# A change to a kernel

A Trainium2 kernel in raw Bass. Each change is traced through the code before it is run; then its result is given, and at the end why.

## The inputs

From the reference program:

~~~python
kernel_name = 'mk_vit_tower_d1_tok_img768_r4_7cfedf'
~~~

The reference program's inputs, by name, type and shape:

~~~text
x: float32 [64, 12, 224, 224]
L0_tok_channel_weights: float32 [12, 192]
L0_attn_w_qkv: float32 [192, 576]
L0_attn_w_proj: float32 [192, 192]
L0_attn_b_proj: float32 [192]
L0_ffn_router_w: float32 [8, 192]
L0_ffn_w1: float32 [8, 192, 768]
L0_ffn_b1: float32 [8, 768]
L0_ffn_w2: float32 [8, 768, 192]
L0_ffn_b2: float32 [8, 192]
~~~

## The kernel

This version passes the check below. Parts that the changes do not touch are left out, as marked.

~~~python
from contextlib import ExitStack
import numpy as np
import concourse.bass as bass
from concourse import mybir
ALU = mybir.AluOpType
ACT = mybir.ActivationFunctionType
F32 = mybir.dt.float32
F32R = mybir.dt.float32r
BF16 = mybir.dt.bfloat16
I32 = mybir.dt.int32
U32 = mybir.dt.uint32
AX = mybir.AxisListType
B, C, IMG, PATCH = 64, 12, 224, 16
G = IMG // PATCH
NTOK = G * G
E = 192
HEADS, HD = 12, 16
NE, FF = 8, 768
EPS = 1e-5
IPS = 4
# ... lines 21 to 27 stand in the diff
HV = HD + 1
NV = HEADS * HV
ATT = E + U
KA = (ATT + 1) // 2
KB = ATT - KA
RES = E + NE
ROW = E + NE + 1
T = 512
TP = T // 128
MC = FF // 128
KH = E // 2
KB1 = E - 128
# ... lines 40 to 48 stand in the diff
TAIL = (TILES - (STEPS - PRO) * TILES_PER_STEP) // TILES_PER_STEP
for _s in range(PRO, STEPS):
    assert 2 * NTOK * IPS * _s - T * (TILES_PER_STEP * (_s - PRO + 1) + 1) > NE * (T - 1)
assert 2 * NTOK * IPS * PRO - T > NE * (T - 1)
# ... lines 53 to 59 stand in the diff
    _C[_n] = (_W, _w)
    _W += _w
CONSTS = _W
def constants():
    c = np.zeros((128, CONSTS), np.float32)
    def put(name, a, rows):
# ... lines 66 to 72 stand in the diff
    put("block", np.kron(np.eye(IPS), np.ones((C, C))), w)
    first = np.zeros((U, NF))
    second = np.zeros((U, NF))
    once = np.ones(NF)
    for i in range(U):
        for k in range(i, U):
            f = FOFF[i] + k - i
            first[i, f] = second[k, f] = 1
            if i == k:
                once[f] = 0.5
    put("self", np.concatenate([first * once, second], 1), U)
    put("selg", np.concatenate([first * once, second, second * once, first], 1), U)
    e00 = np.zeros((U, U))
    e00[0, 0] = 1
    put("e00", e00, U)
    half = np.zeros((NF, NF))
    half[0, 0] = 0.5
    put("half", half, NF)
    wv = np.zeros((U, HEADS, HV))
    wv[0, :, HD] = 1
    put("wvinit", wv, U)
    put("iota", np.tile(np.arange(NE), (128, 1)), 128)
    put("base", np.tile(np.arange(NE) * CAP, (128, 1)), 128)
    t = np.arange(NT)
    put("ids", (t % IPS) * NTOK + (t // IPS) * TOK + np.arange(TOK)[:, None], TOK)
# ... lines 98 to 114 stand in the diff
    b2_d = nc.dram_tensor("b2_d", [NE, 3, E], BF16, kind="Internal").ap()
    with ExitStack() as ctx:
        def sb(name, shape, dt=F32):
            return ctx.enter_context(nc.sbuf_tensor(name, shape, dt))
        def sem(name):
            return ctx.enter_context(nc.semaphore(name))
        ps = ctx.enter_context(nc.psum_tensor("ps", [128, 8, 512], F32))
        cst = sb("cst", [128, CONSTS])
        tri = sb("tri", [TOK, 128], BF16)
        ones = sb("ones", [TOK, 128], BF16)
        mix = cst[0:IPS * C, _C["mixinit"][0]:_C["mixinit"][0] + 2 * IPS * C]
        gram = sb("gram", [C, C + IPS * C])
        cws = sb("cws", [C, E])
        cwc = sb("cwc", [C, E])
        cwT = sb("cwT", [KH, 2, U])
        rts = sb("rts", [NE, E])
        rtT = sb("rtT", [KH, 2, NE])
        small = sb("small", [C, 4])
        smallr = sb("smallr", [NE, 4])
        resA = sb("resA", [KA, RES])
        resB = sb("resB", [KB, RES])
        resT = sb("resT", [KH, 4, KA])
        qk = sb("qk", [HD, 2, HEADS, U])
        amat = sb("amat", [U, HEADS, U])
        afac = sb("afac", [NF, 2, 2, NF])
        atmp = sb("atmp", [NF, 2, NF])
        score = sb("score", [NF, HEADS, NF])
        b2f = sb("b2f", [NE, 2, E])
# ... lines 143 to 151 stand in the diff
        newton = sb("newton", [TOK, 2, NT])
        phi = sb("phi", [TOK, NT, NF])
        gts = sb("gts", [U, IPS, NF])
        phiT = sb("phiT", [NF, NT * TOK])
        gws = sb("gws", [NF, IPS, NV])
        us = sb("us", [NF, HEADS, IPS, HV])
        rden = sb("rden", [TOK, 2, HEADS])
        att = sb("att", [TOK, NT, ATT])
# ... lines 160 to 200 left out
        b2t = sb("b2t", [3, 3, E], BF16)
        xh = sb("xh", [128, 3, T], F32R)
        xl = sb("xl", [128, 3, T], F32R)
        xb = sb("xb", [128, 3, T], F32R)
        hf = sb("hf", [128, 2, T])
        hh = sb("hh", [128, 3, T], F32R)
        hl = sb("hl", [128, 3, T], F32R)
        gmul = sb("gmul", [128, TP, NE])
# ... lines 209 to 214 stand in the diff
            return cst[0:rows, o:o + w]
        d_cst, d_w, d_b2, d_pad = sem("d_cst"), sem("d_w"), sem("d_b2"), sem("d_pad")
        d_x = [sem(f"d_x{i}") for i in range(XSLOTS)]
        d_h1, d_scat, d_add = sem("d_h1"), sem("d_scat"), sem("d_add")
        d_rows = [sem(f"d_rows{i}") for i in range(3)]
# ... lines 220 to 229 stand in the diff
        def given(engine, name, ins):
            ins.then_inc(s_set[engine], 1)
        def set_wait(eng, engine, name):
            eng.wait_ge(s_set[engine], SETUP[engine].index(name) + 1)
        s_dve = sem("dve_step")
        s_dvs = sem("dve_setup")
# ... lines 236 to 243 stand in the diff
        s_gts, s_phTs = sem("moments_copied"), sem("phiT_copied")
        s_gw, s_gws = sem("gw_ready"), sem("gw_copied")
        s_u, s_us = sem("u_ready"), sem("u_copied")
        s_num, s_att = sem("num_ready"), sem("att_ready")
        s_turn, s_tA, s_tB = sem("att_turned"), sem("attT_by_act"), sem("attT_by_dve")
        s_res, s_h1 = sem("residual_ready"), sem("residual_copied")
        s_stored = sem("residual_stored")
        s_gap, s_th, s_norm = sem("gap_ready"), sem("tanh_ready"), sem("rows_normalised")
        s_mask, s_rank = sem("mask_ready"), sem("rank_ready")
        s_slots = sem("slots_ready")
        s_listed = sem("rows_listed")
        s_pick = sem("tile_picked")
        s_free = sem("tile_buffers_free")
        s_xt, s_xa, s_xd = sem("rows_turned"), sem("xT_by_act"), sem("xT_by_dve")
        s_w1h, s_w1l = sem("w1_high_ready"), sem("w1_low_ready")
        s_w2h, s_w2l = sem("w2_high_ready"), sem("w2_low_ready")
        s_h, s_hT, s_hl = sem("hidden_ready"), sem("hidden_gelu"), sem("hidden_low_ready")
        s_n, s_y, s_ys = sem("chunk_added"), sem("y_ready"), sem("y_scaled")
        s_gate = sem("gate_ready")
        s_avail = sem("lists_counted")
        s_waits = sem("waits_passed")
        s_ends = sem("list_ends_ready")
        NUMB, TURN, RESB = (1, 2, 0, 1), (2, 0, 1, 2), (0, 1, 2, 0)
        HB, XB = (3, 4, 5, 3, 5, 4), (4, 3)
        def yout(n):
            return ps[:, 6 + n // 2, (n % 2) * E:(n % 2 + 1) * E]
        def factors(h):
            return ps[0:NF, h % 6, 0:4 * NF].rearrange("p (a b f) -> p b a f", a=2, b=2)
# ... lines 272 to 278 stand in the diff
            for b, names in enumerate(ORDER if with_tiles else [STEP_ALONE]):
                for name in names:
                    before = name[0] == "<"
                    if name[before] in "LJZKMWXNYAF":
                        if with_tiles and name[before] in handlers:
                            handlers[name[before]](j + b - before, b - before,
                                                   *([int(name[before + 1:])] if name[before + 1:] else []))
                    elif name[0] == "P":
                        if with_step and pooling and "P" in handlers:
                            handlers["P"](s, part)
                        part += 1
                    elif with_step:
                        stage, quarter = (name.split(".") + [""])[0:2] if name[0] != "Q" else ("Q", name[1:])
                        if stage in handlers:
                            handlers[stage](s, *([int(quarter)] if quarter else []))
        def schedule(eng, handlers, prime=None, before_tail=None):
            with eng.Fori(0, PRO) as s:
                tiles_do(eng, handlers, s=s, with_tiles=False)
            if prime:
                prime()
            with eng.Fori(PRO, STEPS - 1) as s:
                tiles_do(eng, handlers, s=s, j=(s - PRO) * TILES_PER_STEP)
            s = STEPS - 1
            tiles_do(eng, handlers, s=s, j=(s - PRO) * TILES_PER_STEP, pooling=False)
            if before_tail:
                before_tail()
            with eng.Fori(0, TAIL) as i:
                tiles_do(eng, handlers, j=i * TILES_PER_STEP + (STEPS - PRO) * TILES_PER_STEP, with_step=False)
        def wait_first(eng, signal, value):
            eng.wait_ge(signal, value)
            eng.sem_inc(s_waits, 1)
        block = ctx.enter_context(nc.Block())
        @block.sync
        def _(sp):
# ... lines 313 to 320 stand in the diff
                (resB[E - KA:E - KA + C, 0:E], cw),
                (resB[E - KA + C:KB, 0:E], b_proj.rearrange("(a e) -> a e", a=1)),
                (b2f[:, 0, :], b2), (padi[:], padids),
            ]
            for dst, src in weights:
                sp.dma_start(dst, src).then_inc(d_w, 16)
# ... lines 327 to 333 stand in the diff
            sp.dma_start(out[TOKENS:TOKENS + T].rearrange("(p n) c -> p n c", n=TP),
                         pad[:, :, 0:E]).then_inc(d_pad, 16)
            set_wait(sp, "dve", "b2")
            sp.dma_start(b2_d, b2s[:]).then_inc(d_b2, 16)
# ... lines 338 to 345 stand in the diff
                wait_first(sp, s_pick, j + 1)
                e = sp.value_load(seli[0:1, buf, 0:1], min_val=0, max_val=NE - 1)
                row = sp.value_load(seli[0:1, buf, 1:2], min_val=0, max_val=IDLE)
                sp.wait_ge(s_free, j + 1)
                sp.wait_ge(s_listed, listed)
                w = d_rows[buf]
                sp.dma_start(xr[:, buf], rows_d[bass.ds(row, T)]
                             .rearrange("(p n) c -> p n c", n=TP)).then_inc(w, 16)
                sp.dma_start(b1s[:, buf], b1[bass.ds(e, 1)]
                             .rearrange("b p m -> p (b m)")).then_inc(w, 16)
                sp.dma_start(b2t[:, buf], b2_d[bass.ds(e, 1)]
                             .rearrange("b k c -> k (b c)")).then_inc(w, 16)
            def load_w1(j, buf, first=False):
                e = sp.value_load(seli[0:1, buf, 0:1], min_val=0, max_val=NE - 1)
                if not first:
                    sp.wait_ge(s_w1l, 2 * j)
                for dst, src in ((w1r[:, 0], w1[bass.ds(e, 1), 0:128]), (w1r[0:KB1, 1], w1[bass.ds(e, 1), 128:E]),
                                 (w1r[KB1:128, 1], w1[bass.ds(e, 1), 128:E])):
                    sp.dma_start(dst, src.rearrange("b p f -> p (b f)")).then_inc(d_w1, 16)
            def load_w2(j, buf, first=False):
                e = sp.value_load(seli[0:1, buf, 0:1], min_val=0, max_val=NE - 1)
                if not first:
                    sp.wait_ge(s_w2l, 2 * j)
                sp.dma_start(w2r[:], w2[bass.ds(e, 1)].rearrange("b (m p) f -> p (b m) f", p=128)).then_inc(d_w2, 16)
            listed = [None]
            steps_left = [True]
            def L(j, b):
                load_rows(j + 2, (b + 2) % 3, listed[0])
            def J(j, b):
                load_w1(j + 2, (b + 2) % 3)
            def K(j, b):
                load_w2(j + 1, (b + 1) % 3)
            def S10(s):
                sp.wait_ge(s_h1, s * IPS + IPS)
                for hf in range(2):
                    sp.dma_start(outv[bass.ds(s * IPS, IPS), :, hf].rearrange("b p e -> p b e"),
                                 h1s[:, hf * IPS:(hf + 1) * IPS, 0:E]).then_inc(d_h1, 16)
            handlers = {"P": P, "L": L, "J": J, "K": K, "S10": S10}
# ... lines 384 to 386 left out
            load_w1(0, 0, first=True)
            load_w2(0, 0, first=True)
# ... lines 389 to 393 left out
            steps_left[0] = False
# ... lines 395 to 398 left out
            for e in range(NE):
                end = sp.value_load(endi[0:1, e:e + 1], min_val=e * CAP,
                                    max_val=e * CAP + TOKENS)
                sp.dma_start(rows_d[bass.ds(end, T)].rearrange("(p n) c -> p n c", n=TP), pad[:]).then_inc(d_pad, 16)
# ... lines 403 to 411 left out
        @block.gpsimd
        def _(pool):
# ... lines 414 to 416 left out
            given("pool", "zeros", nc.gpsimd.memset(pad[:], 0.0))
# ... lines 418 to 421 left out
            nc.gpsimd.memset(cwT[:, :, 0:1], 0.0)
            given("pool", "fills", nc.gpsimd.memset(rstd1[:], 1.0))
            pool.wait_ge(d_w, 16 * 9)
            set_wait(pool, "pool", "zeros")
            given("pool", "pad", nc.gpsimd.tensor_copy(pad[:, :, ROW - 1:ROW].bitcast(I32), padi[:].unsqueeze(2)))
            def Q(s, q):
# ... lines 428 to 430 left out
                for t in (2 * q, 2 * q + 1):
                    for k in range(2):
                        pool.indirect_dma_start(
                            rows_d, bass.IndirectOffsetOnAxis(ap=sloti[:, k * NT + t:k * NT + t + 1], axis=0),
# ... lines 435 to 440 left out
            def A(j, b):
                wait_first(pool, s_ys, j * TP + 2 * TP)
                for n in range(TP):
                    pool.indirect_dma_start(
                        out, bass.IndirectOffsetOnAxis(ap=xr[:, b, n, ROW - 1:ROW].bitcast(I32), axis=0),
                        ys[:, b, n, :], None, compute_op=ALU.add).then_inc(d_add, 16)
            def F(j, b):
                pool.wait_ge(d_add, j * (16 * TP) + 2 * 16 * TP)
                pool.sem_inc(s_free, 1)
            def W(j, b, q):
# ... lines 451 to 454 left out
            def Z(j, b, q):
# ... lines 456 to 458 left out
            def prime():
                wait_first(pool, d_pad, 32)
                for n in range(TP):
                    pool.indirect_dma_start(
                        out, bass.IndirectOffsetOnAxis(ap=padi[:, n:n + 1], axis=0),
                        pad[:, n, 0:E], None, compute_op=ALU.add).then_inc(d_add, 16)
                W(-1, -1, 0)
                W(-1, -1, 1)
                Z(-1, -1, 0)
            schedule(pool, {"Q": Q, "A": A, "F": F, "W": W, "Z": Z}, prime=prime)
            F(TILES - 1, TILES - 1)
        @block.scalar
        def _(act):
            copy = nc.scalar.copy
            act.sem_inc(s_ys, TP)
            act.sem_inc(s_hT, 1)
            set_wait(act, "pe", "turned")
            turned = ps[0:KH, 1, 0:4 * KA].rearrange("p (a k) -> p a k", a=4)
            copy(resT[:, 0:2, :], turned[:, 0:2, :])
            given("act", "resT", copy(resT[:, 2:4, 0:KB], turned[:, 2:4, 0:KB]))
            set_wait(act, "pe", "logits")
            copy(resA[:, E:RES], ps[0:KA, 3, 0:NE])
            given("act", "logits", copy(resB[:, E:RES], ps[0:KB, 3, NE:2 * NE]))
            set_wait(act, "pe", "values")
            given("act", "values", copy(wv3[:, :, 0:HD], ps[0:U, 4, 0:E].rearrange("p (h d) -> p h d", h=HEADS)))
            set_wait(act, "pe", "qk")
            given("act", "qk", copy(qk[:].rearrange("p a h u -> p (a h u)"), ps[0:HD, 5, 0:2 * HEADS * U]))
            set_wait(act, "pe", "bmat")
            given("act", "bmat", copy(bmat.rearrange("p (a b) f -> p a (b f)", b=2), ps[0:U, 0:6, 0:4 * NF]))
            for h in range(HEADS):
                set_wait(act, "pe", f"factors{h}")
# ... lines 490 to 499 stand in the diff
                act.wait_ge(s_phT, s + 1)
                copy(phiT[:].rearrange("p (a b) -> p a b", a=2), ps[0:NF, 1:3, 0:IPS * TOK]).then_inc(s_phTs, 1)
            def S4(s):
                act.wait_ge(s_gw, s + 1)
                copy(gws[:].rearrange("p (a b) v -> p a (b v)", a=2), ps[0:NF, 0:2, 0:2 * NV]).then_inc(s_gws, 1)
            def S5(s):
                act.wait_ge(s_u, s + 1)
                hh = HEADS // 2
                w = hh * IPS * HV
                copy(us[:, 0:hh].rearrange("p h i v -> p (h i v)"), ps[0:NF, 2, 0:w])
                copy(us[:, hh:HEADS].rearrange("p h i v -> p (h i v)"), ps[0:NF, 0, 0:w]).then_inc(s_us, 1)
            def S7(s, g):
                act.wait_ge(s_turn, s * 4 + 2 * g + 1)
                copy(attA[:, g * IPS * TOK:(g + 1) * IPS * TOK],
                     ps[0:KA, TURN[2 * g], 0:IPS * TOK]).then_inc(s_tA, 1)
            def S8(s, q):
# ... lines 516 to 518 left out
                copy(h1s[:, 2 * q:2 * q + 2, :],
# ... lines 520 to 529 left out
            def M(j, b, m):
# ... lines 531 to 533 left out
                for dst in (hh[:, m % 3, :], hf[:, m % 2, :]):
                    last = nc.scalar.activation(dst, ps[:, HB[m], :], ACT.Gelu, bias=b1s[:, b, m:m + 1])
                last.then_inc(s_hT, 1)
            def W(j, b, q, first=False):
                cols = slice(q * FF // 2, (q + 1) * FF // 2)
                if not first:
# ... lines 540 to 542 left out
                copy(w1h[:, :, cols], w1r[:, :, cols]).then_inc(s_w1h, 1)
            def Z(j, b, q, first=False):
# ... lines 545 to 547 left out
                if not first:
                    act.wait_ge(s_n, nj * MC + 3 * q)
                copy(w2h[:, 3 * q:3 * q + 3], w2r[:, 3 * q:3 * q + 3]).then_inc(s_w2h, 1)
            def X(j, b, q):
                nb = (b + 1) % 3
                act.wait_ge(s_xt, j * 2 + q + 3)
                if q == 0:
                    copy(xh[:, nb], ps[:, XB[0], :]).then_inc(s_xa, 1)
                else:
                    copy(xb[KB1:128, nb], ps[KB1:128, XB[1], :]).then_inc(s_xa, 1)
            def Y(j, b):
                act.wait_ge(s_gate, j + 1)
                for i in range(TP):
                    if i == 0:
                        act.wait_ge(s_y, j + 1)
                    elif i == 2:
                        act.wait_ge(s_n, j * MC + MC + 3)
                    nc.scalar.activation(ys[:, b, i, :], yout(i), ACT.Copy,
                                         scale=gate[:, b, i:i + 1]).then_inc(s_ys, 1)
            def prime():
                W(-1, -1, 0, first=True)
                W(-1, -1, 1, first=True)
# ... lines 570 to 576 stand in the diff
            mm = nc.tensor.matmul
            ident = const("ident")
            pe.sem_inc(s_n, 3)
            def turn(dst, src):
                n = src.shape[0]
                return nc.tensor.transpose(dst, src, ident[0:n, 0:n])
            set_wait(pe, "dve", "router")
            for hf in range(2):
                cols = slice(hf * KH, (hf + 1) * KH)
                turn(ps[0:KH, 0, hf * C:(hf + 1) * C], cwc[:, cols])
                turn(ps[0:KH, 0, 64 + hf * NE:64 + (hf + 1) * NE], rts[:, cols])
                turn(ps[0:KH, 1, hf * KA:hf * KA + KA], resA[:, cols])
                last = turn(ps[0:KH, 1, (2 + hf) * KA:(2 + hf) * KA + KB], resB[:, cols])
            given("pe", "turned", last)
            set_wait(pe, "pool", "fills")
            set_wait(pe, "dve", "cwT")
            for hf in range(2):
                last = mm(ps[0:C, 2, 0:C], cwT[:, hf, 1:U], cwT[:, hf, 1:U], start=hf == 0, stop=hf == 1)
            given("pe", "gram", last)
            set_wait(pe, "dve", "gram")
            given("pe", "wide", mm(ps[0:C, 2, 64:64 + IPS * C], gram[:, 0:C], const("spread", C),
                                   start=True, stop=True))
# ... lines 599 to 604 stand in the diff
                for hf in range(2):
                    last = mm(ps[0:k, 3, r * NE:(r + 1) * NE], resT[:, 2 * r + hf, 0:k], rtT[:, hf, :],
                              start=hf == 0, stop=hf == 1)
            given("pe", "logits", last)
            for hf in range(2):
                last = mm(ps[0:U, 4, 0:E], cwT[:, hf, :], wqkv[:, hf, 2 * E:3 * E], start=hf == 0, stop=hf == 1)
            given("pe", "values", last)
            for a in range(2):
                for h in range(HEADS):
                    o = (a * HEADS + h) * U
                    for hf in range(2):
                        last = mm(ps[0:HD, 5, o:o + U], wqkv[:, hf, a * E + h * HD:a * E + (h + 1) * HD],
# ... lines 617 to 622 stand in the diff
            set_wait(pe, "dve", "amat")
            for h in range(HEADS):
                last = mm(ps[0:U, h // 2, (h % 2) * 2 * NF:(h % 2 + 1) * 2 * NF], amat[:, h, :],
                          const("self", U), start=True, stop=True)
            given("pe", "bmat", last)
            set_wait(pe, "act", "bmat")
            selg = const("selg", U)
            for h in range(HEADS):
                if h >= 6:
                    set_wait(pe, "dve", f"score{h - 6}")
                for k in range(4):
                    last = mm(ps[0:NF, h % 6, k * NF:(k + 1) * NF], selg[:, k * NF:(k + 1) * NF],
                              bmat[:, h, (k % 2) * NF:(k % 2 + 1) * NF], start=True, stop=True)
# ... lines 636 to 653 stand in the diff
                for i in range(IPS):
                    for hf in range(2):
                        t = hf * IPS + i
                        last = mm(ps[0:U, 0, i * NF:(i + 1) * NF], phi[:, t, 0:U], phi[:, t, :],
                                  start=hf == 0, stop=hf == 1)
                last.then_inc(s_g, 1)
                for t in range(NT):
                    last = turn(ps[0:NF, 1 + t // IPS, (t % IPS) * TOK:(t % IPS + 1) * TOK], phi[:, t, :])
                last.then_inc(s_phT, 1)
            def S4(s):
                pe.wait_ge(s_gts, s + 1)
                pe.wait_ge(s_phTs, s + 1)
                for i in range(IPS):
                    last = mm(ps[0:NF, i // 2, (i % 2) * NV:(i % 2 + 1) * NV], gts[:, i, :],
                              const("wvinit", U), start=True, stop=True)
                last.then_inc(s_gw, 1)
            def S5(s):
                pe.wait_ge(s_gws, s + 1)
                for h in range(HEADS):
                    w = IPS * HV
                    bank, o = (2, h) if h < HEADS // 2 else (0, h - HEADS // 2)
                    last = mm(ps[0:NF, bank, o * w:(o + 1) * w].rearrange("p (i v) -> p i v", i=IPS),
                              score[:, h, :], gws[:, :, h * HV:(h + 1) * HV], start=True, stop=True)
                last.then_inc(s_u, 1)
            def S6(s, q):
# ... lines 679 to 682 left out
                for t in (2 * q, 2 * q + 1):
                    last = mm(ps[0:TOK, NUMB[q], (t % 2) * NV:(t % 2 + 1) * NV],
# ... lines 685 to 687 left out
            def S7(s, g):
# ... lines 689 to 696 left out
            def S8(s, q):
# ... lines 698 to 701 left out
                for t in (2 * q, 2 * q + 1):
                    o = ps[0:TOK, RESB[q], (t % 2) * RES:(t % 2 + 1) * RES]
                    mm(o, attA[:, t * TOK:(t + 1) * TOK], resA[:], start=True, stop=False)
                    last = mm(o, attB[:, t * TOK:(t + 1) * TOK], resB[:], start=False, stop=True)
                last.then_inc(s_res, 1)
            def S9(s):
                pe.wait_ge(s_mask, s + 1)
                w = (NT + 1) * NE
                mm(ps[:, 2, 0:w], tri[:], mask[:], start=True, stop=False)
                for k in range(1, NT + 1):
                    last = mm(ps[:, 2, k * NE:w], ones[:], mask[:, 0:w - k * NE], start=False, stop=k == NT)
                last.then_inc(s_rank, 1)
            def M(j, b, m):
# ... lines 715 to 727 left out
                for i, (w, r) in enumerate(parts):
                    last = mm(ps[:, HB[m], :], w, r, start=i == 0, stop=i == len(parts) - 1)
                last.then_inc(s_h, 1)
            def X(j, b, q, first=False):
# ... lines 732 to 734 left out
                if not first:
# ... lines 736 to 739 left out
            def N(j, b, m):
                if m % 3 == 0:
                    pe.wait_ge(s_w2l, j * 2 + 1 + m // 3)
                for n in range(TP):
                    cols = slice(n * 128, (n + 1) * 128)
                    if m == 0 and n % 2 == 0:
                        pe.wait_ge(s_ys, j * TP + n + 2)
                        mm(ps[:, 6 + n // 2, 0:2 * E].rearrange("p (a e) -> p a e", a=2), ones[0:3, :],
                           b2t[:, b, :].unsqueeze(1).to_broadcast([3, 2, E]), start=True, stop=False)
                    if n == 0:
                        pe.wait_ge(s_hl, j * MC + m + 3)
                    mm(yout(n), hh[:, m % 3, cols], w2h[:, m, :], start=False, stop=False)
                    mm(yout(n), hh[:, m % 3, cols], w2l[:, m, :], start=False, stop=False)
                    last = mm(yout(n), hl[:, m % 3, cols], w2h[:, m, :], start=False,
                              stop=m == MC - 1 and n % 2 == 1)
                    if m == MC - 1 and n == 1:
                        last.then_inc(s_y, 1)
                last.then_inc(s_n, 1)
# ... lines 758 to 764 stand in the diff
            V = nc.vector
            links = {"step": 45, "pick": 9, "gate": 1}
            own_sem = {"step": s_dve, "pick": s_dvp, "gate": s_dvg}
            pos_ = {k: 0 for k in links}
            def mark(ins, kind="step"):
                pos_[kind] += 1
                return ins.then_inc(own_sem[kind], 1)
            def own(i, kind="step", alone=False):
                wait = wait_first if alone else type(dve).wait_ge
                wait(dve, own_sem[kind], i * links[kind] + pos_[kind])
# ... lines 775 to 788 stand in the diff
                n_set[0] += 1
# ... lines 790 to 795 stand in the diff
            given("dve", "copies", V.tensor_copy(tri[:], const("tri", TOK)))
            dve.wait_ge(d_w, 16 * 9)
            link(V.tensor_reduce(small[:, 0:1], cws[:], AX.X, ALU.add))
            link(V.tensor_scalar(small[:, 1:2], small[:, 0:1], -1.0 / E, None, ALU.mult))
            given("dve", "cwc", V.tensor_scalar(cwc[:], cws[:], small[:, 1:2], None, ALU.add))
            link(V.tensor_reduce(smallr[:, 0:1], rts[:], AX.X, ALU.add))
            link(V.tensor_scalar(smallr[:, 1:2], smallr[:, 0:1], -1.0 / E, None, ALU.mult))
            given("dve", "router", V.tensor_scalar(rts[:], rts[:], smallr[:, 1:2], None, ALU.add))
            set_wait(dve, "pe", "turned")
            given("dve", "cwT", V.tensor_copy(cwT[:, :, 1:U], ps[0:KH, 0, 0:2 * C].rearrange("p (a c) -> p a c", a=2)))
            given("dve", "rtT", V.tensor_copy(rtT[:], ps[0:KH, 0, 64:64 + 2 * NE].rearrange("p (a c) -> p a c", a=2)))
            set_wait(dve, "pe", "gram")
            given("dve", "gram", V.tensor_scalar(gram[:, 0:C], ps[0:C, 2, 0:C], 1.0 / E, None, ALU.mult))
            set_wait(dve, "pe", "wide")
            given("dve", "wide", V.tensor_copy(gram[:, C:C + IPS * C], ps[0:C, 2, 64:64 + IPS * C]))
# ... lines 811 to 816 stand in the diff
                in1=const("e00", U).unsqueeze(1).to_broadcast([U, HEADS, U]), op0=ALU.mult, op1=ALU.add))
            set_wait(dve, "pool", "fills")
            for h in range(HEADS):
                for p in range(PARTS * h // HEADS, PARTS * (h + 1) // HEADS):
                    P(-1, p, first=True)
                set_wait(dve, "act", f"factors{h}")
                if h:
                    set_wait(dve, "dve", f"score{h - 1}")
                link(V.tensor_tensor(atmp[:], factors(h)[:, 0], afac[:, h % 2], ALU.mult))
                given("dve", f"score{h}", V.tensor_tensor(score[:, h, :], atmp[:, 0], atmp[:, 1], ALU.add))
            set_wait(dve, "dve", f"score{HEADS - 1}")
            given("dve", "score", V.tensor_scalar(score[0:1, :, 0:1], score[0:1, :, 0:1], 0.5, None, ALU.add))
# ... lines 829 to 832 left out
            given("dve", "b2", V.tensor_copy(b2s[:, 2], b2f[:, 0]))
            def inverse_root(s, y, v):
                mark(V.tensor_scalar(y.bitcast(I32), v.bitcast(I32), -0.5, float(0x5f3759df), ALU.mult, ALU.add))
                own(s)
                for _ in range(3):
                    mark(V.tensor_tensor(newton[:, 0], y, y, ALU.mult))
                    own(s)
                    mark(V.scalar_tensor_tensor(out=newton[:, 1], in0=newton[:, 0], scalar=-0.5, in1=v,
                                                op0=ALU.mult, op1=ALU.mult))
                    own(s)
                    mark(V.scalar_tensor_tensor(out=y, in0=newton[:, 1], scalar=1.5, in1=y,
                                                op0=ALU.add, op1=ALU.mult))
                    own(s)
            att_ch = att[:, :, E:E + C]
            def S2(s):
                dve.wait_ge(s_mix, s + 1)
                mixed = ps[0:TOK, 1, 0:192].rearrange("p (a b c) -> p a b c", a=2, b=2 * IPS)
                att4 = att_ch.rearrange("p (a b) c -> p a b c", a=2)
                mark(V.tensor_copy(att4, mixed[:, :, 0:IPS]))
                own(s)
                mark(V.tensor_tensor(prod[:].rearrange("p (a b) c -> p a b c", a=2), att4, mixed[:, :, IPS:2 * IPS],
                                     ALU.mult))
                own(s)
                mark(V.tensor_reduce(var1[:], prod[:], AX.X, ALU.add))
                own(s)
                mark(V.tensor_scalar(var1[:], var1[:], EPS, None, ALU.add))
                own(s)
                inverse_root(s, rstd1[:], var1[:])
                mark(V.tensor_tensor(phi[:, :, 1:U], att_ch, bc(rstd1[:], C), ALU.mult))
                own(s)
                for i in range(1, U):
                    last = V.tensor_tensor(phi[:, :, FOFF[i]:FOFF[i] + U - i], phi[:, :, i:U],
                                           phi[:, :, i:i + 1].to_broadcast([TOK, NT, U - i]), ALU.mult)
                last.then_inc(s_phi, 1)
            def S6(s, q):
# ... lines 868 to 871 left out
                mark(V.reciprocal(rden[:].unsqueeze(3), num[:, :, :, HD:HV]))
                own(s)
                V.tensor_tensor(att[:, 2 * q:2 * q + 2, 0:E].rearrange("p a (h d) -> p a h d", h=HEADS),
                                num[:, :, :, 0:HD], bc(rden[:], HD), ALU.mult).then_inc(s_att, 1)
            def S7(s, g):
# ... lines 877 to 879 left out
            def S8(s, q):
# ... lines 881 to 885 left out
            def S10(s):
# ... lines 887 to 892 left out
                V.tensor_scalar(var2[:].unsqueeze(2), mv[:, :, 1:2], EPS, None, ALU.add)
                V.tensor_tensor(gap[:].unsqueeze(2), top[:, :, 0:1], top[:, :, 1:2], ALU.subtract)
                mark(V.tensor_copy(idxf[:].rearrange("p k t -> p t k"), topi[:, :, 0:2]))
                own(s)
                mark(V.tensor_tensor(hot[:], bc(idxf[:].rearrange("p k t -> p (k t)"), NE),
                                     const("iota", TOK).unsqueeze(1).to_broadcast([TOK, 2 * NT, NE]), ALU.is_equal))
# ... lines 899 to 901 left out
            def R(s):
                inverse_root(s, rstd2[:], var2[:])
                V.scalar_tensor_tensor(out=shift2[:].unsqueeze(2), in0=mv[:, :, 0:1], scalar=-1.0,
                                       in1=rstd2[:].unsqueeze(2), op0=ALU.mult, op1=ALU.mult)
                V.tensor_tensor(gap[:], gap[:], rstd2[:], ALU.mult).then_inc(s_gap, 1)
            def S11(s):
                dve.wait_ge(s_listed, s + 1)
                mark(V.tensor_copy(rows[:, :, ROW - 1:ROW].bitcast(I32), ids[:].unsqueeze(2)))
                own(s)
                mark(V.tensor_scalar(ids[:], ids[:], float(IPS * NTOK), None, ALU.add))
                dve.wait_ge(s_th, s + 1)
                V.tensor_scalar(gk[:, 0], th[:], 0.5, 0.5, ALU.mult, ALU.add)
                mark(V.tensor_scalar(gk[:, 1], th[:], -0.5, 0.5, ALU.mult, ALU.add))
                own(s)
                mark(V.tensor_tensor(hotw[:], hot[:], bc(gk[:].rearrange("p k t -> p (k t)"), NE), ALU.mult))
                own(s)
                mark(V.tensor_tensor(rows[:, :, E:E + NE], hotw[:, 0:NT, :], hotw[:, NT:2 * NT, :], ALU.add))
            def S9(s):
                dve.wait_ge(s_rank, s + 1)
                own(s)
                mark(V.tensor_tensor(pos[:].rearrange("p (t e) -> p t e", t=NT),
                                ps[0:TOK, 2, 0:NT * NE].rearrange("p (t e) -> p t e", t=NT),
                                base[0:TOK].unsqueeze(1).to_broadcast([TOK, NT, NE]), ALU.add))
# ... lines 925 to 927 left out
                mark(V.tensor_tensor(hotw[:].rearrange("p (k t) e -> p k (t e)", k=2),
                                     hot[:].rearrange("p (k t) e -> p k (t e)", k=2),
                                     pos[:].unsqueeze(1).to_broadcast([TOK, 2, NT * NE]), ALU.mult))
# ... lines 931 to 939 left out
            def S1(s):
                pos_["step"] = 0
                if primed:
                    count_rows(s - PRO + 2)
            def L(j, b):
# ... lines 945 to 954 left out
                then(V.tensor_scalar(hotE[:, nb], const("iota"), pick[:, 0:1], None, ALU.is_equal))
                then(V.tensor_tensor(tmpE[:], hotE[:, nb], cons[:], ALU.mult))
                V.tensor_reduce(pick[:, 2:3], tmpE[:], AX.X, ALU.add)
                then(V.scalar_tensor_tensor(out=cons[:], in0=hotE[:, nb], scalar=float(T), in1=cons[:],
                                            op0=ALU.mult, op1=ALU.add))
                then(V.tensor_scalar(pick[:, 3:4], pick[:, 2:3], -1.0, float(IDLE), ALU.mult, ALU.add))
                then(V.scalar_tensor_tensor(out=pick[:, 4:5], in0=pick[:, 3:4], scalar=pick[:, 1:2],
                                            in1=pick[:, 2:3], op0=ALU.mult, op1=ALU.add))
# ... lines 963 to 965 left out
            def X(j, b, q, first=False):
                nb = (b + 1) % 3
                if q == 0:
# ... lines 969 to 971 left out
                    if not first:
                        dve.wait_ge(s_gate, j + 1)
                    mark(V.tensor_tensor(gmul[:], xr[:, nb, :, E:E + NE],
                                         hotE[:, nb].unsqueeze(1).to_broadcast([128, TP, NE]), ALU.mult), "gate")
# ... lines 976 to 982 left out
            def M(j, b, m):
                dve.wait_ge(s_hT, j * MC + m + 2)
                V.tensor_tensor(hl[:, m % 3, :], hf[:, m % 2, :], hh[:, m % 3, :].bitcast(F32),
                                ALU.subtract).then_inc(s_hl, 1)
            def prime():
                primed.append(True)
                count_rows(1)
                L(-2, -2)
                L(-1, -1)
                X(-1, -1, 0, first=True)
# ... lines 993 to 996 left out
            schedule(dve, {"P": P, "S1": S1, "S2": S2, "S6": S6, "S7": S7, "S8": S8, "S10": S10, "R": R,
                           "S11": S11, "S9": S9, "L": L, "M": M, "X": X},
# ... lines 999 to 1002 left out
def kernel(**inputs):
# ... lines 1004 to 1007 left out
    def give(name, a):
        arrays[name] = np.ascontiguousarray(a)
        args.append(nc.dram_tensor(name, arrays[name].shape, mybir.dt.from_np(arrays[name].dtype),
                                   kind="ExternalInput").ap())
    for name in _INS:
        a = np.asarray(inputs[name])
# ... lines 1014 to 1021 left out
    return got[:TOKENS].reshape(B, NTOK, E)
~~~

## The check

Each version is built for the chip and then run in the instruction-level simulator with its race detector on. The run must end, and the outputs must be finite and agree with the reference within bounds. A version can fail by a data race, a semaphore race, a deadlock, NaN or inf, wrong values, a read of memory that it has not written, or a refusal by the build. The simulator fills memory that was never written with NaN and refuses most reads of bytes that still belong to an earlier tile.

## Change 1, to the kernel above

~~~diff
--- before.py
+++ after.py
@@ -21,7 +21,9 @@
 STEPS = B // IPS
 TOK = NTOK // 2
 NT = 2 * IPS
-ROWP = IMG // 2
+BC = 8
+ROWP = BC * G
+COLS = PATCH * IMG
 U = C + 1
 NF = U * (U + 1) // 2
 FOFF = [sum(U - a for a in range(i)) for i in range(U)]
@@ -40,9 +42,10 @@
 TOKENS = B * NTOK
 CAP = TOKENS + T
 IDLE = NE * CAP
-CHUNKS = 2 * IPS
-XSLOTS = 4
-CH = C // 2
+CHUNKS = IPS * C // BC
+XSLOTS = 3
+HALVES = 2
+JH = G // HALVES
 TILES_PER_STEP = 3
 PRO = 4
 TILES = 57
@@ -53,7 +56,7 @@
 assert TILES * T > 2 * TOKENS + NE * (T - 1)
 _C = {}
 _W = 0
-for _n, _w in (("ident", 128), ("rowsel", G), ("mixinit", 2 * IPS * C), ("spread", IPS * C), ("block", IPS * C),
+for _n, _w in (("ident", 128), ("rowof", G), ("mixinit", 2 * IPS * C), ("spread", IPS * C), ("block", IPS * C),
                ("self", 2 * NF), ("selg", 4 * NF),
                ("e00", U), ("half", NF), ("wvinit", NV), ("iota", NE), ("base", NE), ("ids", NT),
                ("tri", 128)):
@@ -66,7 +69,7 @@
         o, w = _C[name]
         c[:rows, o:o + w] = np.asarray(a, np.float32).reshape(rows, w)
     put("ident", np.eye(128), 128)
-    put("rowsel", np.arange(ROWP)[:, None] // (PATCH // 2) == np.arange(G), ROWP)
+    put("rowof", np.arange(ROWP)[:, None] % G == np.arange(G), ROWP)
     w = IPS * C
     put("mixinit", np.eye(w, 2 * w), w)
     put("spread", np.tile(np.eye(C), (1, IPS)), C)
@@ -98,17 +101,17 @@
     put("tri", np.arange(TOK)[:, None] < np.where(np.arange(128) < TOK, np.arange(128), 0), TOK)
     pad = np.arange(TOKENS, TOKENS + T, dtype=np.int32).reshape(128, TP)
     return c, pad
-STEP_ALONE = ("S1 S2 S3 S4 " + 21 * "P " + "S5 S6.0 S6.1 S6.2 S6.3 P P P P S7.0 S7.1 P P P P P P S8.0 P S8.1 P S8.2 P S8.3 P S10 "
-              "R P P V.0 V.1 V.2 V.3 S11 P P S9 P P P P P P P P P Q0 Q1 Q2 Q3").split()
+STEP_ALONE = ("S1 S2 S3 S4 P P P P P S5 S6.0 S6.1 S6.2 S6.3 P S7.0 S7.1 P S8.0 S8.1 S8.2 S8.3 P S10 "
+              "R P V.0 V.1 V.2 V.3 S11 P S9 P P Q0 Q1 Q2 Q3").split()
 ORDER = [
-    """S1 P P P P M0 P P M1 P Z1 K S2 M2 P P N0 M3 P P W0 X0 P <F N1 P S3 M4 L X1 P P N2 P S4 M5 P W1 J N3 Z0 P P S5
+    """S1 P M0 M1 Z1 K S2 M2 P N0 M3 W0 X0 P <F N1 S3 M4 L X1 N2 P S4 M5 W1 J N3 Z0 S5
        P""".split(),
-    """M0 P S6.0 <N4 P M1 <N5 P <Y Z1 <A S6.1 P K M2 S6.2 P N0 P M3 P S6.3 W0 S7.0 X0 P N1 S7.1 <F P M4 L P S8.0 X1 P P
-       N2 S8.1 P M5 P S8.2 W1 J N3 P S8.3 Z0 P P S10""".split(),
-    """M0 P <N4 R M1 <N5 P <Y Z1 <A K V.0 S11 M2 P S9 P N0 V.1 M3 V.2 W0 P <F X0 N1 V.3 P M4 Q0 P X1 P N2 Q1 M5 N3 N4 N5
-       Y L W1 Z0 Q2 J P P P Q3 A""".split(),
+    """M0 S6.0 <N4 M1 <N5 <Y Z1 <A S6.1 P K M2 S6.2 N0 M3 S6.3 W0 S7.0 X0 P N1 S7.1 <F M4 L S8.0 X1 P
+       N2 S8.1 M5 S8.2 W1 J N3 S8.3 Z0 P S10""".split(),
+    """M0 <N4 R M1 <N5 <Y Z1 <A K V.0 S11 M2 P S9 N0 V.1 M3 V.2 W0 <F X0 N1 V.3 M4 Q0 P X1 N2 Q1 M5 N3 N4 N5
+       Y L W1 Z0 Q2 J P Q3 A""".split(),
 ]
-PARTS = IPS * C
+PARTS = CHUNKS * HALVES
 assert STEP_ALONE.count("P") == sum(o.count("P") for o in ORDER) == PARTS
 def vit_layer(nc, x, cw, w_qkv, w_proj, b_proj, router, w1, b1, w2, b2, consts, padids, out):
     rows_d = nc.dram_tensor("rows_d", [IDLE + T, ROW], F32, kind="Internal").ap()
@@ -143,9 +146,10 @@
         b2s = sb("b2s", [NE, 3, E], BF16)
         pad = sb("pad", [128, TP, ROW])
         padi = sb("padi", [128, TP], I32)
-        xbuf = sb("xbuf", [ROWP, XSLOTS, CH, 2 * IMG])
-        red = sb("red", [ROWP, IPS, C, G])
-        pT = sb("pT", [IPS * C, G, G])
+        xbuf = sb("xbuf", [ROWP, XSLOTS, COLS])
+        red = sb("red", [ROWP, CHUNKS, G])
+        placed = sb("placed", [ROWP, CHUNKS, G, G])
+        mixk = sb("mixk", [ROWP, CHUNKS, 2 * IPS * C])
         prod = sb("prod", [TOK, NT, C])
         var1 = sb("var1", [TOK, NT])
         rstd1 = sb("rstd1", [TOK, NT])
@@ -209,6 +213,7 @@
         gate = sb("gate", [128, 3, TP])
         ys = sb("ys", [128, 3, TP, E])
         bmat = ys[0:U].rearrange("p a n e -> p (a n e)")[:, 0:HEADS * 2 * NF].rearrange("p (h f) -> p h f", h=HEADS)
+        repeat = placed[0:IPS * C].rearrange("p k i j -> p (k i j)")[:, 0:CHUNKS * ROWP]
         wqkv = w1r[0:KH].rearrange("p a f -> p (a f)")[:, 0:2 * 3 * E].rearrange("p (a f) -> p a f", a=2)
         def const(name, rows=128):
             o, w = _C[name]
@@ -220,10 +225,10 @@
         d_w1, d_w2 = sem("d_w1"), sem("d_w2")
         SETUP = {
             "pool": ["zeros", "fills", "pad"],
-            "dve": ["copies", "cwc", "router", "cwT", "rtT", "gram", "wide", "mix", "amat"]
+            "dve": ["copies", "cwc", "router", "cwT", "rtT", "gram", "wide", "mix", "mixk", "amat"]
                    + [f"score{h}" for h in range(HEADS)] + ["score", "b2"],
             "act": ["resT", "logits", "values", "qk", "bmat"] + [f"factors{h}" for h in range(HEADS)],
-            "pe": ["turned", "gram", "wide", "blocks", "logits", "values", "qk", "amat", "bmat"]
+            "pe": ["turned", "gram", "wide", "blocks", "mixk", "logits", "values", "qk", "amat", "bmat"]
                   + [f"factors{h}" for h in range(HEADS)],
         }
         s_set = {e: sem(f"set_{e}") for e in SETUP}
@@ -236,8 +241,7 @@
         s_dvp = sem("dve_pick")
         s_dvg = sem("dve_gate")
         s_pooled = sem("pooled")
-        s_psum1 = sem("rows_summed")
-        s_pT = sem("pT_ready")
+        s_placed = sem("pooled_placed")
         s_mix = sem("mix_ready")
         s_phi = sem("phi_ready")
         s_g, s_phT = sem("moments_ready"), sem("phiT_turned")
@@ -272,7 +276,7 @@
         def tile_landed(j, buf):
             return (j - buf) * 16 + 48
         wv3 = const("wvinit", U).rearrange("p (h v) -> p h v", h=HEADS)
-        xv = x.rearrange("b c (p r) w -> b p c (r w)", r=2)
+        xv = x.rearrange("b c (i r) w -> (b c i) (r w)", r=PATCH)
         outv = out[0:TOKENS].rearrange("(b h p) e -> b p h e", h=2, p=TOK)
         def tiles_do(eng, handlers, s=None, j=None, with_tiles=True, with_step=True, pooling=True):
             part = 0
@@ -313,8 +317,7 @@
             sp.dma_start(cst[:], consts).then_inc(d_cst, 16)
             def load_chunk(s, k):
                 sp.dma_start(xbuf[:, k % XSLOTS],
-                             xv[bass.ds(s * IPS + k // 2, 1), :, CH * (k % 2):CH * (k % 2) + CH]
-                             .rearrange("b p c w -> p (b c) w")).then_inc(d_x[k % XSLOTS], 16)
+                             xv[bass.ds(s * (CHUNKS * ROWP) + k * ROWP, ROWP)]).then_inc(d_x[k % XSLOTS], 16)
             weights = [
                 (cws[:], cw), (wqkv, w_qkv.rearrange("(h p) f -> p h f", p=KH)), (rts[:], router),
                 (resA[:, 0:E], w_proj[0:KA]), (resB[0:E - KA, 0:E], w_proj[KA:E]),
@@ -327,7 +330,7 @@
             for k in range(XSLOTS):
                 load_chunk(0, k)
             for k in range(CHUNKS):
-                sp.wait_ge(s_pooled, CH * (k + 1))
+                sp.wait_ge(s_pooled, HALVES * (k + 1))
                 load_chunk((k + XSLOTS) // CHUNKS, (k + XSLOTS) % CHUNKS)
             set_wait(sp, "pool", "pad")
             sp.dma_start(rows_d[IDLE:IDLE + T].rearrange("(p n) c -> p n c", n=TP), pad[:]).then_inc(d_pad, 16)
@@ -338,8 +341,8 @@
             sp.wait_ge(d_b2, 16)
             sp.wait_ge(d_pad, 32)
             def P(s, p):
-                k = p // CH + XSLOTS
-                if p % CH == CH - 1 and (k < CHUNKS or steps_left[0]):
+                k = p // HALVES + XSLOTS
+                if p % HALVES == HALVES - 1 and (k < CHUNKS or steps_left[0]):
                     sp.wait_ge(s_pooled, s * PARTS + PARTS + p + 1)
                     load_chunk(s + 1 + k // CHUNKS, k % CHUNKS)
             def load_rows(j, buf, listed):
@@ -490,10 +493,6 @@
                 if h >= 2:
                     set_wait(act, "dve", f"score{h - 2}")
                 given("act", f"factors{h}", copy(afac[:, h % 2], factors(h)[:, 1]))
-            def S1(s):
-                act.wait_ge(s_psum1, s + 1)
-                copy(pT[:].rearrange("p i j -> p j i"),
-                     ps[0:IPS * C, 0, 0:NTOK].rearrange("p (j i) -> p j i", j=G)).then_inc(s_pT, 1)
             def S3(s):
                 act.wait_ge(s_g, s + 1)
                 copy(gts[:].rearrange("p i f -> p (i f)"), ps[0:U, 0, 0:IPS * NF]).then_inc(s_gts, 1)
@@ -570,7 +569,7 @@
                 X(-1, -1, 0)
                 X(-1, -1, 1)
                 Z(-1, -1, 0, first=True)
-            schedule(act, {"S1": S1, "S3": S3, "S4": S4, "S5": S5, "S7": S7, "S8": S8, "V": V, "M": M, "W": W, "Z": Z,
+            schedule(act, {"S3": S3, "S4": S4, "S5": S5, "S7": S7, "S8": S8, "V": V, "M": M, "W": W, "Z": Z,
                            "X": X, "Y": Y}, prime=prime)
         @block.tensor
         def _(pe):
@@ -599,6 +598,12 @@
             set_wait(pe, "dve", "wide")
             given("pe", "blocks", mm(ps[0:IPS * C, 2, 128:128 + IPS * C], const("spread", C), gram[:, C:C + IPS * C],
                                      start=True, stop=True))
+            set_wait(pe, "dve", "mix")
+            for k in range(CHUNKS):
+                last = mm(ps[0:ROWP, 6 + k // 3, (k % 3) * 2 * IPS * C:(k % 3 + 1) * 2 * IPS * C],
+                          repeat[:, k * ROWP:(k + 1) * ROWP], mix,
+                          start=True, stop=True)
+            given("pe", "mixk", last)
             set_wait(pe, "dve", "rtT")
             set_wait(pe, "act", "resT")
             for r, k in ((0, KA), (1, KB)):
@@ -617,6 +622,7 @@
                                   cwT[:, hf, :], start=hf == 0, stop=hf == 1)
             given("pe", "qk", last)
             set_wait(pe, "act", "qk")
+            set_wait(pe, "dve", "mixk")
             for h in range(HEADS):
                 last = mm(ps[0:U, 6, h * U:(h + 1) * U], qk[:, 0, h, :], qk[:, 1, h, :], start=True, stop=True)
             given("pe", "amat", last)
@@ -636,18 +642,12 @@
                 given("pe", f"factors{h}", last)
             set_wait(pe, "dve", "b2")
             def S1(s):
-                pe.wait_ge(s_pooled, s * PARTS + PARTS)
-                lhs = red[:].rearrange("p i c j -> p (i c) j")
-                for jj in range(G):
-                    last = mm(ps[0:IPS * C, 0, jj * G:(jj + 1) * G], lhs[:, :, jj], const("rowsel", ROWP),
-                              start=True, stop=True)
-                last.then_inc(s_psum1, 1)
-            def S2(s):
-                pe.wait_ge(s_pT, s + 1)
+                pe.wait_ge(s_placed, s * 2 + 2)
                 for hf in range(2):
-                    last = mm(ps[0:TOK, 1, hf * 96:(hf + 1) * 96],
-                              pT[:, hf * G // 2:(hf + 1) * G // 2, :].rearrange("p i j -> p (i j)"), mix,
-                              start=True, stop=True)
+                    for k in range(CHUNKS):
+                        last = mm(ps[0:TOK, 1, hf * 96:(hf + 1) * 96],
+                                  placed[:, k, hf * G // 2:(hf + 1) * G // 2, :].rearrange("p i j -> p (i j)"),
+                                  mixk[:, k], start=k == 0, stop=k == CHUNKS - 1)
                 last.then_inc(s_mix, 1)
             def S3(s):
                 pe.wait_ge(s_phi, s + 1)
@@ -758,7 +758,7 @@
             def prime():
                 X(-1, -1, 0, first=True)
                 X(-1, -1, 1, first=True)
-            schedule(pe, {"S1": S1, "S2": S2, "S3": S3, "S4": S4, "S5": S5, "S6": S6, "S7": S7, "S8": S8,
+            schedule(pe, {"S1": S1, "S3": S3, "S4": S4, "S5": S5, "S6": S6, "S7": S7, "S8": S8,
                           "S9": S9, "M": M, "X": X, "N": N}, prime=prime)
         @block.vector
         def _(dve):
@@ -775,14 +775,22 @@
             def bc(ap, n):
                 return ap.unsqueeze(len(ap.shape)).to_broadcast(list(ap.shape) + [n])
             def P(s, p, first=False):
-                k, c = p // CH, p % CH
-                if p == 0 and not first:
-                    dve.wait_ge(s_psum1, s + 1)
-                if c == 0:
+                k, h = p // HALVES, p % HALVES
+                if h == 0:
                     dve.wait_ge(d_x[k % XSLOTS], (s + 1) * (16 * CHUNKS // XSLOTS) + 16 * (k // XSLOTS) + 16)
-                V.tensor_reduce(red[:, k // 2, CH * (k % 2) + c, :],
-                                xbuf[:, k % XSLOTS, c, :].rearrange("p (r j w) -> p j r w", r=2, j=G),
+                V.tensor_reduce(red[:, k, JH * h:JH * h + JH],
+                                xbuf[:, k % XSLOTS].rearrange("p (r j w) -> p j r w", r=PATCH, j=G)[:, JH * h:JH * h + JH],
                                 AX.XY, ALU.add).then_inc(s_pooled, 1)
+                if p % (PARTS // 2) == PARTS // 2 - 1:
+                    q = p // (PARTS // 2)
+                    n = CHUNKS // 2
+                    dve.wait_ge(s_pooled, (s + 1) * PARTS + p + 1)
+                    if not first:
+                        dve.wait_ge(s_mix, s + 1)
+                    V.tensor_tensor(placed[:, n * q:n * q + n],
+                                    red[:, n * q:n * q + n].unsqueeze(2).to_broadcast([ROWP, n, G, G]),
+                                    const("rowof", ROWP).unsqueeze(1).unsqueeze(3).to_broadcast([ROWP, n, G, G]),
+                                    ALU.mult).then_inc(s_placed, 1)
             dve.sem_inc(s_hl, 2)
             n_set = [0]
             def link(ins):
@@ -790,6 +798,8 @@
                 ins.then_inc(s_dvs, 1)
                 dve.wait_ge(s_dvs, n_set[0])
             dve.wait_ge(d_cst, 16)
+            V.tensor_copy(repeat.rearrange("p (c i) -> p c i", i=G),
+                          const("ident", IPS * C)[:, 0:IPS * C].unsqueeze(2).to_broadcast([IPS * C, IPS * C, G]))
             V.tensor_copy(base[:], const("base"))
             V.tensor_copy(cons[:], const("base"))
             V.tensor_copy(ids[:], const("ids", TOK))
@@ -811,6 +821,9 @@
             set_wait(dve, "pe", "blocks")
             given("dve", "mix", V.tensor_tensor(mix[:, IPS * C:2 * IPS * C], ps[0:IPS * C, 2, 128:128 + IPS * C],
                                                 const("block", IPS * C), ALU.mult))
+            set_wait(dve, "pe", "mixk")
+            given("dve", "mixk", V.tensor_copy(mixk[:].rearrange("p (a k) n -> p a (k n)", a=2),
+                                               ps[0:ROWP, 6:8, 0:3 * 2 * IPS * C]))
             set_wait(dve, "pe", "amat")
             given("dve", "amat", V.scalar_tensor_tensor(
                 out=amat[:], in0=ps[0:U, 6, 0:HEADS * U].rearrange("p (h u) -> p h u", h=HEADS), scalar=HD ** -0.5,
~~~

### Trace

**Step 1, the diff in order.**
- Constants: `BC=8`, `ROWP=112`, `COLS=3584`, `CHUNKS=6`, `XSLOTS=3`, `HALVES=2`, `JH=7`; constant `rowof` replaces `rowsel` at the same width.
- `STEP_ALONE`, `ORDER`, `PARTS`: fewer `P` entries.
- SBUF: `xbuf` and `red` reshaped, `pT` gone, `placed` and `mixk` new, `repeat` aliases `placed`.
- `SETUP`: `mixk` for dve and pe. Semaphores `s_psum1` and `s_pT` go, `s_placed` comes.
- SP: `xv`, `load_chunk`, pooled waits.
- ACT: `S1` removed.
- PE: `mixk` matmuls in banks 6 and 7; wait before `amat`; `S1` writes bank 1; `S2` removed.
- DVE: new `P`, the fill of `repeat`, the copy to `mixk`.

**Step 2, part counts.** Does the assert hold? `STEP_ALONE` has 5 after S4, then one each after S6.3, S7.1, S8.3, R and S11, then 2: 12. `ORDER` has 5 (before M0, before N0, after X0, after N2, at the end), 4 (after S6.1, X0, X1, Z0) and 3 (after M2, Q0, J): 12. `PARTS` = 6·2 = 12. In setup, `PARTS*h//HEADS` gives exactly one part per head.

**Step 3, input rows.** `xv` merges (b c i) and (r w), both contiguous, into 10752 rows of 3584. One step covers 4·12·14 = 672 rows, which is 6·112. Row p of chunk k holds image-channel k·8 + p//14 and patch row p%14. `rowof` uses `% G`, which matches. The reduce views 3584 as (16, 14, 16) and takes 7 values of j, reducing r and w, with three free dims, as many as before. Output `red[:, k, 7h:7h+7]` has 7 elements, and both halves fill 14.

**Step 4, slot semaphores.** Each slot gets two loads a step, so 32. For s=-1: k=0 waits 16 and k=3 waits 32 on slot 0. For s=0: k=0 waits 48. On SP, the first loads are chunks 0 to 2; then k=0 waits `s_pooled` ≥ 2 and loads (0,3), and k=3 waits 8 and loads (1,0), ending at (1,2). In `P(0,1)`: k=3, wait 12+2 = 14, load (1,3) into slot 0, whose previous content, chunk (1,0), is parts 13 and 14. `P(0,11)`: k=8, loads (2,2) after 24. A new load goes out only after both halves of the old chunk are pooled, so increments for one slot never overlap in flight. SP's last-step loop is left out; the guard `k < CHUNKS or steps_left[0]` keeps its meaning.

**Step 5, can loads starve DVE?** DVE part 6 needs the load issued at SP part 1, part 8 that of 3, part 10 that of 5, and part 0 of the next step that of 7. The lead is half a step, as with 4 of 8 slots before. SP's `S10` sits after the ninth part and waits for residual copies whose producers stand earlier in the order. No cycle shows.

**Step 6, `red` and `placed` on DVE.** At p=5 and p=11 the wait is `(s + 1) * PARTS + p + 1`: 6 and 12 for s=-1, 66 for s=4, p=5. These equal the increments to date, so the reduces have landed before the multiply reads them; the Trainium skill's VectorE page says the drain alone would not make that safe. Is `red[:, 0]` overwritten while the p=5 multiply still reads? It is rewritten at p=0 of the next round; between them p=11 waits on reduces issued after that multiply, on a strict FIFO engine. `red[:, 3]` is rewritten at p=6, after many `own` waits on later instructions. Closed.

**Step 7, `placed` between DVE and PE.** PE `S1(s)` waits `s*2 + 2`: s=0 needs the two setup multiplies, s=15 needs 32, supplied by `P(14,11)`. `P(s,5)` overwrites `placed[:, 0:3]`, which `S1(s)` reads; it waits `s_mix` ≥ s+1, raised by the last matmul of `S1(s)`, and matmuls complete in program order. DVE `S2(s)`, earlier in the order, already passed that value, so no deadlock. The setup calls skip the wait, and PE has read nothing but `repeat` then.

**Step 8, `repeat` alias.** Written by DVE straight after `d_cst`, 672 of 1176 columns on 48 rows. PE reads it after `set_wait(pe, "dve", "mix")`, a much later DVE instruction. The first write of `placed` comes in the score loop, after DVE's `set_wait(dve, "pe", "mixk")`. Ordered on both sides.

**Step 9, `mixk`.** lhsT [48,112] and rhs [48,96] give row p = mix row k·8 + p//14. Banks 6 and 7, three regions of 96: 288 columns, inside 512. Each matmul starts and stops alone, so clearing the bank's bits harms nothing. The DVE copy reads `ps[0:112, 6:8, 0:288]` into (2, 288), matching the order of k. Bank 6 is next written by `amat`, behind `set_wait(pe, "dve", "mixk")`. Lists and issue order agree: pe blocks, mixk, logits; dve mix, mixk, amat. PE's other work meanwhile is in banks 3, 4 and 5.

**Step 10, the mixing matmul.** `placed[p,k,i,j]` = red[p,k,j]·(p%14==i). The stationary slice is 7·14 = 98 columns, and summing over p and k gives the sum over channels for token (i,j). Output [98,96] per half, six accumulating matmuls; the start for hf=1 clears bits of a finished group only. DVE `S2` reads the same 192 columns. The multiply's operands each have three free dims with zero steps on inputs only; all are SBUF from partition 0.

**Step 11, bank 1 written earlier on PE.** Did removed `s_pT` order it? `S1(s)` waits on `P(s-1,11)`, which follows DVE `S10` and `S9` of the previous step; `S9` waits `s_rank`, PE's rank matmul, which needed `s_mask` from the residual copies. Bank 1's last user is residual q=1, copied by ACT before that. Parts of those handlers are left out, but the chain is visible. For s=0, PE waits `b2`, after all scores and factor copies. Bank 0 loses its ACT reader; `S3` writes it after `s_phi`.

**Step 12, removed waits and space.** The printed users of `s_psum1`, `s_pT` and `pT` are gone, and unhandled stage names are skipped. `P` uses no `mark`, so 45 links stand. `xbuf` stays at 43008 bytes; the rest grows from 3472 to 7344, under 4 KiB; the total cannot be formed from the printed lines.

**Step 13, weighing.** No fault found. The riskiest new access is the overwrite of `placed`, which PE reads and `repeat` aliases; `dve.wait_ge(s_mix, s + 1)` and `set_wait(dve, "pe", "mixk")` close it. The forecast is a pass, with unseen SBUF totals the main doubt.

Verdict before the run: it passes the check (chance of passing: 87 in 100).

### Result

The version passed the check. It also gave the right result on a Trainium2 chip.

## Why change 1 passed

A near version failed with a data race:

~~~text
PsumBankConflict: PSUM bank conflict (core 0): PE WRITE(ps) and the earlier DVE READ(ps) both use PSUM bank 6, partitions 0-31, and nothing orders them: the earlier instruction is DVE instruction #17 and engine PE is only synchronized with DVE instructions through #16.
Prior Instruction I-4924 : DVE TensorCopy wait:S[set_pe]>=5 out=[dt.float32@mixk_set:[[576, 112], [1, 576]]] in=[dt.float32@ps_set+3072:[[4096, 112], [512, 2], [1, 288]]]  update:S[set_dve]++1
[cut]
~~~

From that version to this one:

~~~diff
--- before.py
+++ after.py
@@ -623,4 +623,5 @@
             given("pe", "qk", last)
             set_wait(pe, "act", "qk")
+            set_wait(pe, "dve", "mixk")
             for h in range(HEADS):
                 last = mm(ps[0:U, 6, h * U:(h + 1) * U], qk[:, 0, h, :], qk[:, 1, h, :], start=True, stop=True)
~~~

The easiest place to break was PSUM bank 6 in setup. PE's `mixk` matmuls fill banks 6 and 7, and DVE empties both with one copy of `ps[0:ROWP, 6:8, 0:3 * 2 * IPS * C]`. PE then writes the `amat` products into `ps[0:U, 6, ...]`. The change's `set_wait(pe, "dve", "mixk")`, placed before that loop, holds PE until the copy is done.

The near version lacks only that line. Its message names the pair: a PE write against the DVE TensorCopy into `mixk`, both in bank 6, partitions 0-31. It adds that PE is synchronized with DVE only through instruction #16, while the copy is #17; #16 is likely the `mix` multiply PE waited for before its `mixk` matmuls. The remaining wait before the loop, `set_wait(pe, "act", "qk")`, is on ACT and says nothing of DVE's copy.

The rule is in the message and in the Trainium skill's PSUM page: two engines may not use one bank and quadrant at once, and a semaphore keeps them apart. U is 13, so the products sit in the first quadrant, which the 112-partition read covers.

The other new sharing, `placed`, is held by `dve.wait_ge(s_mix, s + 1)` and by the `mixk` wait before the score loop.

The trace in hindsight. The forecast was right. Step 9 decided it: it put the `amat` write to bank 6 behind `set_wait(pe, "dve", "mixk")`, the line whose removal gives the reported conflict. The closing step ranked the `placed` overwrite as riskiest instead.

Step 5 is false in part: "SP's `S10` sits after the ninth part" holds for `ORDER` (5 + 4), but in `STEP_ALONE` it follows the eighth (5 + 1 + 1 + 1). Its finding of no cycle stands. Step 11's "Bank 0 loses its ACT reader" is too wide: only the copy in ACT's `S1` goes, while ACT's `S3`, `S4` and `S5` still read bank 0.

Steps 4, 11 and 12 leaned on left-out lines: SP's last-step loop, the residual and mask handlers, and the SBUF total. The pass settles the doubt about space for this build.

To carry over. When a change routes new matmul results through a PSUM bank that a later matmul already uses, check that PE waits for the engine that reads those results before the later write; a wait on a different engine orders it only if the reader's completion follows from that wait, through that engine's own waits or a chain of other engines' waits.
